# A change to a kernel

A Trainium2 kernel in raw Bass. Each change is traced through the code before it is run; then its result is given, and at the end why.

## The inputs

From the reference program:

~~~python
kernel_name = 'mk_metaformer_d1_conv_nhwc768_r4_41262d'
~~~

The reference program's inputs, by name, type and shape:

~~~text
x: float32 [4, 32, 32, 192]
L0_conv_Wq: float32 [192, 192]
L0_conv_bq: float32 [192]
L0_conv_Wk: float32 [192, 192]
L0_conv_bk: float32 [192]
L0_conv_Wv: float32 [192, 192]
L0_conv_bv: float32 [192]
L0_conv_Wp: float32 [192, 192]
L0_conv_bp: float32 [192]
L0_conv_rel_h: float32 [63, 16]
L0_conv_rel_w: float32 [63, 16]
L0_ffn_w1: float32 [768, 192]
L0_ffn_b1: float32 [768]
L0_ffn_alpha_w1: float32 [768]
L0_ffn_alpha_a1: float32 [192]
L0_ffn_w2: float32 [192, 768]
L0_ffn_b2: float32 [192]
L0_ffn_alpha_w2: float32 [192]
L0_ffn_alpha_a2: float32 [768]
~~~

## The kernel

This version passes the check below. Parts that the changes do not touch are left out, as marked.

~~~python
from contextlib import ExitStack
import concourse.bass as bass
from concourse import mybir
F32 = mybir.dt.float32
F16 = mybir.dt.float16
BF16 = mybir.dt.bfloat16
ALU = mybir.AluOpType
ACT = mybir.ActivationFunctionType
AX_X = mybir.AxisListType.X
P = 128
BATCH, GRID, C = 4, 32, 192
SEQ = GRID * GRID
TOKENS = BATCH * SEQ
NH = 12
HD = C // NH
QUAD = 4
NQUAD = NH // QUAD
QC = QUAD * HD
UNITS = BATCH * NQUAD
REL = 2 * GRID - 1
HALF = C // 2
GROUP = 512
TILES = GROUP // P
GROUPS = TOKENS // GROUP
HID = 768
HT = HID // P
KT = SEQ // P
SLOT = 32
PER = 8
CHUNKS = GRID // PER
BLK = GRID // 2
MAGIC = 1.5 * 2.0 ** 23
QN, QP = -8.0, 7.0
def need(eng, sem, value):
    if not isinstance(value, int) or value > 0:
        eng.wait_ge(sem, value)
class Group:
    def __init__(self, it, s):
        self.it, self.s, self.n = it, s, it * 2 + s
        self.first = isinstance(it, int) and self.n == 0
        self.last = isinstance(it, int) and self.n == GROUPS - 1
# ... lines 42 to 47 left out
class Phase:
# ... lines 49 to 55 left out
    def sb(self, name, shape, dt):
        return self.stack.enter_context(self.nc.sbuf_tensor(f"{self.name}_{name}", shape, dt))
    def ps(self, name, shape, dt):
        return self.stack.enter_context(self.nc.psum_tensor(f"{self.name}_{name}", shape, dt))
    def sem(self, name):
        return self.stack.enter_context(self.nc.semaphore(f"{self.name}_{name}"))
# ... lines 62 to 69 left out
class Keep:
    def __init__(self, nc, stack, name):
        self.nc, self.stack, self.name = nc, stack, name
    sb, sem = Phase.sb, Phase.sem
class Operands(Keep):
# ... lines 75 to 78 left out
    A_AT, MAX_ROW, B_AT = 4 * HD, 4 * HD + 2 * BLK, 4 * HD + 2 * BLK + 2
# ... lines 80 to 82 left out
    def __init__(self, nc, stack, kept, qk_dram, v_dram, bias_dram):
# ... lines 84 to 89 left out
        self.max_zeroed = self.sem("max_zeroed")
        self.consts, self.const_step, self.hot_out = self.sem("consts"), self.sem("const_step"), self.sem("hot_out")
        self.hot_copied = self.sem("hot_copied")
        self.loaded = [self.sem(f"loaded{i}") for i in range(3)]
        self.q_in, self.q_spread = ([self.sem(f"{n}{i}") for i in range(2)] for n in ("q_in", "q_spread"))
# ... lines 95 to 101 left out
        first = self.mix_q[0][:, :, :, :].bitcast(F32).rearrange("p v j t -> p (v j t)")
        self.full_area, first = first[:, 0:6 * GROUP], first[:, 6 * GROUP:]
        self.diff_area, self.weight_area = first[:, 0:CHUNKS * PER * P], first[:, CHUNKS * PER * P:]
        self.bias_stored = [self.sem(f"bias_stored{i}") for i in range(3)]
        self.image0_stored = self.sem("image0_stored")
    def make_consts(self, pool, hot_a, hot_b, parity):
# ... lines 108 to 117 left out
        rows, cols = [[-1, BLK], [0, BLK]], [[0, BLK], [-1, BLK]]
# ... lines 119 to 125 left out
        for tile, at, n, pattern in marks:
# ... lines 127 to 132 left out
    def load_hot(self, sp, hot_a, hot_b, parity):
        sp.wait_ge(self.consts, 3)
        for pair in range(QUAD // 2):
            for half in range(2):
                dst = self.mix_k[0][self.MAX_ROW:self.B_AT, 2 * pair:2 * pair + 2, half * GROUP:(half + 1) * GROUP]
                sp.dma_start(dst, parity[:, :, :]).then_inc(self.hot_out, 16)
        rows = []
        for part in range(2):
            rows += [(slice(self.A_AT + part, self.MAX_ROW, 2), hot_a, BLK), (slice(self.B_AT + part, P, 2), hot_b, BLK - 1)]
        for at, hot, n in rows:
            sp.dma_start(self.mix_k[0][at, :, :], hot[0:n, :].unsqueeze(1).to_broadcast([n, QUAD, SEQ])).then_inc(self.hot_out, 16)
    def load_zeros(self, sp, parity):
        for row in range(2):
            dst = self.mix_q[0][self.MAX_ROW + row:self.MAX_ROW + row + 1, :, :, :].rearrange("p v j t -> p (v j t)").rearrange("p (n t) -> p n t", t=GROUP)
            sp.dma_start(dst, parity[row:row + 1, 1 - row, :].unsqueeze(1).to_broadcast([1, dst.shape[1], GROUP])).then_inc(self.hot_out, 16)
# ... lines 148 to 151 left out
    def zero_max(self, pool, i):
        rows = self.mix_q[i][self.MAX_ROW:self.B_AT, :, :, :].bitcast(F32).rearrange("p v j t -> p (v j t)")
        pool.memset(rows, 0.0).then_inc(self.max_zeroed, 1)
    def load_kv(self, sp, image, i):
        for r, part in enumerate((0, 1, 0, 1)):
            sp.dma_start(self.mix_k[i][r:self.A_AT:4, :, :].rearrange("p j t -> p (j t)"), self.q_or_k(image, i, 1, part)).then_inc(self.loaded[i], 16)
        sp.dma_start(self.v_u[i][:, :, :, :].rearrange("p k h e -> p k (h e)"),
                     self.v_dram[bass.ds(image, 1), :, :, i * QUAD * SLOT:(i + 1) * QUAD * SLOT].rearrange("b p k e -> (b p) k e")).then_inc(self.loaded[i], 16)
    def loads_of(self, buf, images):
        return 16 * (self.N_LOADS * images - (4 if buf < 2 else 0))
    def load_first_q(self, sp, i):
        for r, part in enumerate((0, 0, 1, 1)):
# ... lines 164 to 166 left out
    def q_or_k(self, image, i, which, part):
        chunk, half = ((which, i), (2, which))[i == 2]
        src = self.qk_dram[bass.ds(image, 1), chunk, part, half * QC:(half + 1) * QC, :]
        return src.rearrange("b (d j) t -> (b d) (j t)", d=HD)
    def load_q(self, sp, image, i):
        for r, part in enumerate((0, 0, 1, 1)):
            src = self.q_or_k(image, i, 0, part).unsqueeze(1).to_broadcast([HD, self.VARIANTS, QUAD * SEQ])
            sp.dma_start(self.mix_q[i][r:self.A_AT:4, :, :, :].rearrange("p v j t -> p v (j t)"), src).then_inc(self.loaded[i], 16)
    def load_bias(self, sp, u, i):
# ... lines 176 to 178 left out
        for part in range(2):
            for at, n, fill in ((self.A_AT, BLK, a_parts), (self.B_AT, BLK - 1, b_parts)):
                rows = slice(at + part, at + 2 * n, 2)
                for variant, t, first in fill:
                    src = self.bias_dram[bass.ds(u, 1), part, t, first * QUAD:(first + n) * QUAD, :]
                    src = src.rearrange("u (r j) q -> (u r) (j q)", j=QUAD)
                    if fill is a_parts and variant == 3:
                        sp.dma_start(self.mix_q[i][rows, 3:5, :, :].rearrange("p v j t -> p v (j t)"),
                                     src.unsqueeze(1).to_broadcast([n, 2, QUAD * SEQ])).then_inc(self.loaded[i], 16)
# ... lines 188 to 201 stand in the diff
        widths = [TILES * C] * self.YRING + [TILES * C] * 2 + [TILES * C // 2] * 2 + [TILES * 6, TILES * 2, TILES, 4 * TILES] * 2 + [TILES, TILES, P // 2, HT]
        assert sum(widths) <= rest.shape[1]
        places, at = [], 0
        for n in widths:
            places.append(rest[:, at:at + n])
# ... lines 207 to 215 left out
        ring = rest[:, 2 * TILES * C:4 * TILES * C]
        self.o_turned, self.o_inv_rows, self.o_last = (ring[:, i * GROUP:(i + 1) * GROUP] for i in range(3))
        self.o_inv = self.sb("o_inv", [P, GROUP // SLOT], F32)
        self.zeroed, self.ident_made, self.pool_consts = (self.sem(n) for n in ("zeroed", "ident_made", "pool_consts"))
        self.proj_done, self.y_done, self.stats_done, self.aggr_done, self.eps_done, self.pow_done, self.scaled_pow, self.newton = (
            self.sem(n) for n in ("proj_done", "y_done", "stats_done", "aggr_done", "eps_done", "pow_done", "scaled_pow", "newton"))
        self.yn_done, self.yr_done, self.yq_done, self.t_done, self.res_done = (
            self.sem(n) for n in ("yn_done", "yr_done", "yq_done", "t_done", "res_done"))
# ... lines 224 to 251 stand in the diff
        dve.wait_ge(self.proj_done, g.n + 1)
        need(dve, self.res_done, g.n - self.YRING + 1)
        dve.tensor_tensor(y_g[:, :, :], p_ps[:, :, 0:C], self.x_in[g.s][:, :, :], ALU.add).then_inc(self.y_done, 1)
        dve.wait_ge(self.y_done, g.n + 1)
# ... lines 256 to 269 left out
    def normalise(self, dve, g):
# ... lines 271 to 282 left out
        last.then_inc(self.yn_done, 1)
        dve.wait_ge(self.yn_done, g.n + 1)
        dve.tensor_scalar(self.y_r[:, :, :], self.y_n[:, :, :], MAGIC, MAGIC + QP, ALU.add, ALU.min).then_inc(self.yr_done, 1)
        dve.wait_ge(self.yr_done, g.n + 1)
# ... lines 287 to 293 stand in the diff
class RelTables(Keep):
    def __init__(self, nc, stack, ops, rel_h, rel_w):
        super().__init__(nc, stack, "rt")
        tables = [ops.row_table, self.sb("col_table", [P, 2 * GRID * P], F16)]
        self.tab = [x[:, :].rearrange("p (h a m) -> p h a m", h=2, a=GRID) for x in tables]
        self.diff = [ops.diff_area[:, c * PER * P:(c + 1) * PER * P].rearrange("p (n m) -> p n m", m=P) for c in range(CHUNKS)]
        self.rel_made, self.diff_done, self.tab_hi, self.tab_lo = (self.sem(n) for n in ("rel_made", "diff_done", "tab_hi", "tab_lo"))
# ... lines 301 to 303 left out
        self.rel = [self.sb(f"rel{t}", [P, REL, QUAD], F32) for t in range(2)]
        self.rel_rows = [self.sb(f"rel_rows{t}", [P, REL], F32) for t in range(2)]
        self.own2 = self.sb("own2", [P, P // QUAD, QUAD], F32)
        self.own = self.sb("own", [P, QUAD], F32)
        self.mask_step, self.rel_in, self.own_made = (self.sem(n) for n in ("mask_step", "rel_in", "own_made"))
    def make_mask(self, pool):
# ... lines 310 to 312 left out
        pool.affine_select(out=own2[:, :, :], in_=own2[:, :, :], compare_op=ALU.not_equal, fill=1.0, base=0,
                           pattern=[[-QUAD, P // QUAD], [-1, QUAD]], channel_multiplier=1).then_inc(mask_step, 1)
    def load(self, sp):
        for t, src in enumerate((self.rel_h, self.rel_w)):
            for part in range(2):
                sp.dma_start(self.rel_rows[t][part * QC:(part + 1) * QC, :], src.unsqueeze(1).to_broadcast([HD, QUAD, REL])).then_inc(self.rel_in, 16)
# ... lines 319 to 340 left out
    def make_high(self, act, c):
        act.wait_ge(self.diff_done, c + 1)
        act.activation(self.table_part(c, 0), self.diff[c % CHUNKS][:, :, :], ACT.Copy).then_inc(self.tab_hi, 1)
    def make_low(self, dve, c):
        dve.wait_ge(self.tab_hi, c + 1)
        dve.tensor_tensor(self.table_part(c, 1), self.diff[c % CHUNKS][:, :, :], self.table_part(c, 0), ALU.subtract).then_inc(self.tab_lo, 1)
def phase_project(nc, x, wq, bq, wk, bk, wv, bv, tables, ops, prepare, qk_dram, v_dram):
    with Phase(nc, "pr") as ph:
# ... lines 349 to 369 left out
        weights_in = ph.sem("weights_in")
        zeroed, ident_made, consts_made, pool_consts = (ph.sem(n) for n in ("zeroed", "ident_made", "consts_made", "pool_consts"))
        x_loaded = [ph.sem(f"x_loaded{s}") for s in range(2)]
        stored = [ph.sem(f"stored{s}") for s in range(2)]
        stats_done, aggr_done, eps_done, pow_done = (ph.sem(n) for n in ("stats_done", "aggr_done", "eps_done", "pow_done"))
        newton, xn_done, xt_ready, t_done = (ph.sem(n) for n in ("newton", "xn_done", "xt_ready", "t_done"))
        qk_done, v_done, f32_done, hi_done, lo_done, v_out = (
            ph.sem(n) for n in ("qk_done", "v_done", "f32_done", "hi_done", "lo_done", "v_out"))
# ... lines 378 to 384 left out
        def _(sp):
            def load(g):
                sp.dma_start(x_in[g.s][:, :, :], x_v[bass.ds(g.n, 1), :, :, :].rearrange("n p t c -> (n p) t c")).then_inc(x_loaded[g.s], 16)
# ... lines 388 to 393 left out
            def emit(g):
# ... lines 395 to 397 left out
                image = g.it
                for c in range(3):
                    sp.wait_ge(hi_done, g.n * 3 + c + 1)
                    sp.wait_ge(lo_done, g.n * 3 + c + 1)
                    dst = qk_dram[bass.ds(image, 1), c, :, :, g.s * GROUP:(g.s + 1) * GROUP]
                    sp.dma_start(dst.rearrange("b h r t -> (b r) h t"), parts[g.s][:, c, :, :]).then_inc(stored[g.s], 16)
                    for half, quad in (((0, 0), (1, 1)), (), ((0, 2),))[c]:
                        for part in range(2):
                            sp.dma_start(ops.q_parts[quad][part * QC:(part + 1) * QC, bass.ds(image, 1), g.s * GROUP:(g.s + 1) * GROUP],
                                         parts[g.s][half * QC:(half + 1) * QC, c, part:part + 1, :]).then_inc(stored[g.s], 16)
                sp.wait_ge(v_out, g.n + 1)
                sp.dma_start(v_dram[bass.ds(image, 1), :, g.s * TILES:(g.s + 1) * TILES, :].rearrange("b p t e -> (b p) t e"),
                             v_st[g.s][:, :, :, :].rearrange("p t h e -> p t (h e)")).then_inc(stored[g.s], 16)
            each_group(sp, emit)
            for s in range(2):
                sp.wait_ge(stored[s], 16 * per_group * (GROUPS // 2))
        @block.gpsimd
        def _(pool):
            make_identity(pool, ident, zeroed, ident_made)
            pool.memset(eps[:, :], 1e-6).then_inc(pool_consts, 1)
            pool.memset(half_neg[:, :], -0.5).then_inc(pool_consts, 1)
            pool.wait_ge(pool_consts, 2)
# ... lines 420 to 438 left out
        def _(dve):
            def measure(g):
                x_g, st, mv, rs = x_in[g.s], stats[g.s], meanvar[g.s], rstd[g.s]
                dve.wait_ge(x_loaded[g.s], (g.it + 1) * 16)
# ... lines 443 to 466 left out
            dve.memset(s_qk[:, 1:2], HD ** -0.5).then_inc(consts_made, 1)
            dve.memset(s_qk[QC:P, 2:3], HD ** -0.5).then_inc(consts_made, 1)
# ... lines 469 to 553 left out
def phase_rel_bias(nc, tables, bias_dram, ops, prepare):
# ... lines 555 to 559 left out
    with Phase(nc, "rb") as ph:
# ... lines 561 to 563 left out
        mm_done, hi_done, lo_done = (ph.sem(n) for n in ("mm_done", "hi_done", "lo_done"))
        stored, stages = ops.bias_stored, len(ops.bias_stored)
        by_column = [m[:, :, :].rearrange("p j t -> p (j t)").rearrange("p (C c b R r) -> p b C R c r", C=2, c=BLK, b=BATCH, R=2) for m in ops.mix_k[1:]]
        q_turned = ph.sem("q_turned")
# ... lines 568 to 572 left out
        def _(pool):
            def turn_queries(quad):
                if quad >= 2:
                    pool.wait_ge(mm_done, (work.index((quad - 2, 1)) + 1) * chunks)
                q = q_parts[quad][:, :, :].rearrange("p b (R C r c) -> p b C R c r", R=2, C=2, r=BLK)
                for half in range(2):
                    for image in range(BATCH):
                        pool.tensor_copy(by_column[quad % 2][:, image, half, :, :, :], q[:, image, half, :, :, :]).then_inc(q_turned, 1)
                pool.wait_ge(q_turned, (quad + 1) * 2 * BATCH)
# ... lines 582 to 587 left out
        def _(sp):
# ... lines 589 to 593 left out
            sp.wait_ge(tables.tab_lo, 2 * CHUNKS)
# ... lines 595 to 603 left out
        def _(pe):
            for i, (quad, t) in enumerate(work):
                q = q_parts[quad][:, :, :].rearrange("p b (R C r c) -> p b R C r c", R=2, C=2, r=BLK)
                for ch in range(chunks):
                    k = i * chunks + ch
                    if t == 1 and ch * PER % BLK == 0:
                        pe.wait_ge(q_turned, (quad * 2 + ch * PER // BLK + 1) * BATCH)
                    if i == work.index((0, 1)):
                        pe.wait_ge(tables.tab_lo, CHUNKS + ch + 1)
# ... lines 613 to 621 left out
        def spots(i, t, ch):
            half, first = divmod(ch * PER, BLK)
# ... lines 624 to 638 left out
        def _(act):
            def store(i):
                quad, t = work[i]
                act.wait_ge(hi_done, (i + 1) * chunks)
                act.wait_ge(lo_done, (i + 1) * chunks)
                first = 1 if quad == 0 else 0
                dst = bias_dram.rearrange("(b g) h t r q -> g h t r b q", g=NQUAD)
                if first:
                    for part in range(2):
                        act.dma_start(dst[quad, part, t][:, 0:first, :], stage[i % stages][:, part, 0:first, :]).then_inc(ops.image0_stored, 16)
                for part in range(2):
                    act.dma_start(dst[quad, part, t][:, first:, :], stage[i % stages][:, part, first:, :]).then_inc(stored[i % stages], 16)
# ... lines 651 to 668 left out
        def _(dve):
            for c in LOW_LEFT:
                tables.make_low(dve, c)
            for i, (quad, t) in enumerate(work):
# ... lines 673 to 680 left out
                if i in SPREAD_AFTER:
                    dve.wait_ge(ops.q_in[0], 16 * 4)
                    dve.wait_ge(prep.scaled, 1)
                    dve.wait_ge(tables.tab_lo, 2 * CHUNKS)
                    for variant in SPREAD_AFTER[i]:
                        dve.tensor_copy(ops.variant_of_q(0, variant), ops.variant_of_q(0, 0)).then_inc(ops.q_spread[0], 1)
def phase_attention(nc, ops, ffn_in, wt, out_dram):
    STEPS = 2 * KT
# ... lines 689 to 692 left out
    LEAD = 3
    SRING, RRING = 3, 2
    Q_BY_ACT, Q_BY_POOL = (1, 2), (3, 4)
    with Phase(nc, "at") as ph:
        mix_q, mix_k, v_u, ident16 = ops.mix_q, ops.mix_k, ops.v_u, ops.ident16
        MAX_ROW, TILE_ORDER = ops.MAX_ROW, ops.TILE_ORDER
        consts, loaded = ops.consts, ops.loaded
        neg_max = [ph.sb(f"neg_max{h}", [P, QUAD // 2, TILES, SLOT], F16) for h in range(2)]
        o_sb = [ph.sb(f"o_sb{i}", [P, GROUP], F32) for i in range(2)]
# ... lines 702 to 708 left out
        s_filled, s_taken, max_spread, pv_done = (ph.sem(n) for n in ("s_filled", "s_taken", "max_spread", "pv_done"))
        row_scored, reduced, neg_cleared = ph.sem("row_scored"), ph.sem("reduced"), ph.sem("neg_cleared")
        o_out, sums_turned, inv_done, inv_spread, norm_done = (
            ph.sem(n) for n in ("o_out", "sums_turned", "inv_done", "inv_spread", "norm_done"))
        o_stored = ffn_in.o_stored
        block = ph.block()
        class Unit:
            def __init__(self, u, image, static):
                self.u, self.image, self.buf = u, image, static % 3
                self.quad = static % NQUAD
                self.turn = image
                self.first, self.last = isinstance(u, int) and u == 0, isinstance(u, int) and u == UNITS - 1
            def after(self, k):
                static = self.buf + k
                return Unit(self.u + k, self.image + static // 3, static)
        BEFORE_FIRST = Unit(-1, -1, -1)
        def each_unit(eng, emit):
            for u in range(UNITS):
                emit(Unit(u, u // NQUAD, u))
# ... lines 728 to 730 left out
        TURN_IN = ((2 * KT - LEAD) % STEPS, KT - LEAD)
# ... lines 732 to 736 left out
        for u in range(UNITS):
            for n in range(STEPS):
                for j in range(QUAD):
                    use_of["scores", u * STEPS + n, j] = len(use_of)
                for half in (1, 0):
                    if n == TURN_IN[half] and (half == 1 or u + 1 < UNITS):
                        use_of["turn", u * 2 + 1 if half else (u + 1) * 2] = len(use_of)
        def turn_use(unit, half):
            return use_of["turn", unit.u * 2 + half]
# ... lines 746 to 752 stand in the diff
            return (unit.u * 2 + half) * len(SPREADS) + [variant < last for first, last in SPREADS].index(True) + 1
        @block.gpsimd
        def _(pool):
            def spread_max(unit, half):
                rows = mix_q[unit.buf][MAX_ROW:MAX_ROW + 2, :, :, half * GROUP:(half + 1) * GROUP]
                pool.wait_ge(s_taken, turn_use(unit, half) + 1)
                pool.tensor_copy(rows[:, 0, 1::2, :], rows[:, 0, 0::2, :]).then_inc(max_spread, 1)
                pool.wait_ge(max_spread, spreads_done(unit, half, 0))
                for first, last in SPREADS[1:]:
                    pool.tensor_copy(rows[:, first:last, :, :], rows[:, 0:1, :, :].to_broadcast([2, last - first, QUAD, GROUP])).then_inc(max_spread, 1)
# ... lines 763 to 770 stand in the diff
                pool.tensor_copy(ops.variant_of_q(1, variant), ops.variant_of_q(1, 0)).then_inc(ops.q_spread[1], 1)
            spread_max(Unit(0, 0, 0), 0)
            def emit(unit):
                if unit.first:
                    pool.wait_ge(ops.image0_stored, 16 * 4)
                    for stored in ops.bias_stored:
                        pool.wait_ge(stored, 32 * 2)
                if unit.u + 2 < UNITS:
                    need(pool, pv_done, unit.u * STEPS)
                    ops.zero_max(pool, unit.after(2).buf)
                if not unit.first:
                    pool.wait_ge(max_spread, spreads_done(unit, 0, ops.VARIANTS - 1))
                    pool.wait_ge(ops.max_zeroed, min(unit.u + 2, UNITS - 1))
                    normalise(unit.after(-1), 1)
                    pool.wait_ge(norm_done, unit.u * 2)
                if unit.u == UNITS - 2:
# ... lines 787 to 793 left out
                    spread_max(unit.after(1), 0)
            each_unit(pool, emit)
            ffn_in.inverse_std(pool, FIRST, wt.inv_a1)
        @block.sync
# ... lines 798 to 805 stand in the diff
            sp.wait_ge(ops.bias_stored[0], 32 * 2)
            ops.load_bias(sp, 1, 1)
            ffn_in.load_wp(sp)
            def emit(unit):
                nxt = unit.after(2)
                if unit.first:
                    for stored in ops.bias_stored:
                        sp.wait_ge(stored, 32 * 2)
                if nxt.u < UNITS:
                    need(sp, pv_done, unit.u * STEPS)
                    ops.load_q(sp, nxt.image, nxt.buf)
                    ops.load_kv(sp, nxt.image, nxt.buf)
                if not unit.first:
                    store(unit.after(-1), 1)
                if nxt.u < UNITS:
                    ops.load_bias(sp, nxt.u, nxt.buf)
# ... lines 822 to 828 stand in the diff
                store(unit, 0)
            each_unit(sp, emit)
            sp.wait_ge(ffn_in.y_done, 1)
            ffn_in.load(sp, FIRST.after(2))
        @block.tensor
        def _(pe):
            def score_row(unit, at):
                owner, i = (unit, at) if at < ROWS else (unit.after(1), at - ROWS)
                j, qt = i // TILES % QUAD, i // (ROWS // 2) * TILES + i % TILES
                count = unit.u * ROWS + at
                need(pe, reduced, count - RRING + 1)
                for variant, first, n in ops.SEGMENTS:
                    last = pe.matmul(r_ps[count % RRING][:, first // GROUP, first % GROUP:first % GROUP + n],
                                     mix_q[owner.buf][:, variant, j, qt * P:(qt + 1) * P],
                                     mix_k[owner.buf][:, j, first:first + n], start=True, stop=True)
                last.then_inc(row_scored, 1)
            def turn(unit, half):
                use = turn_use(unit, half)
                pe.wait_ge(reduced, unit.u * ROWS + (half + 1) * (ROWS // 2))
                need(pe, s_taken, use - SRING + 1)
                for pair in range(QUAD // 2):
                    last = pe.transpose(max_rows(use)[:, pair, :], neg_max[half][:, pair, :, :].rearrange("p t e -> p (t e)"), ident16[:, :])
                last.then_inc(s_filled, 1)
            def scores(unit, n, j):
                half, kt = n // KT, TILE_ORDER[n % KT]
                use = use_of["scores", unit.u * STEPS + n, j]
                need(pe, s_taken, use - SRING + 1)
# ... lines 856 to 858 left out
            def weigh(unit, n):
# ... lines 860 to 862 left out
                pe.wait_ge(s_taken, use_of["scores", step, QUAD - 1] + 1)
                if at == 0:
                    need(pe, o_out, unit.u * 2 + half)
                for j in range(QUAD):
                    last = pe.matmul(o_ps[j * SLOT:(j + 1) * SLOT, :], v_u[unit.buf][:, kt, j, :], probs[n % PRING][:, j, :],
                                     start=(at == 0), stop=(at == KT - 1), tile_position=(0, j * SLOT))
# ... lines 869 to 873 left out
            for n in range(STEPS):
# ... lines 875 to 877 left out
                if n == TURN_IN[0]:
                    turn(Unit(0, 0, 0), 0)
            def emit(unit):
                nxt = unit.after(1)
                for n in range(STEPS):
# ... lines 883 to 886 left out
                    if ROWS in todo and unit.first:
# ... lines 888 to 893 left out
                    for j in range(QUAD):
                        scores(unit, n, j)
                        for at in todo[ROWS_BEFORE[j]:ROWS_BEFORE[j + 1]]:
                            score_row(unit, at)
                        part = (n - PROJECT_FROM) * 2 + j // 2
# ... lines 899 to 905 stand in the diff
                                last.then_inc(ffn_in.proj_done, 1)
                    if n == TURN_IN[1]:
                        turn(unit, 1)
                    if n == TURN_IN[0] and not unit.last:
# ... lines 910 to 912 left out
                    elif not unit.first:
                        weigh(unit.after(-1), STEPS + n - LAG)
            each_unit(pe, emit)
            last = Unit(UNITS - 1, BATCH - 1, UNITS - 1)
# ... lines 917 to 919 left out
        def _(act):
            def exps(unit, n):
                step = unit.u * STEPS + n
                need(act, pv_done, step - PRING + 1)
                for j in range(QUAD):
# ... lines 925 to 927 left out
            def row_max_in(unit, half):
                use = turn_use(unit, half)
                act.wait_ge(s_filled, use + 1)
                rows = mix_q[unit.buf][MAX_ROW:MAX_ROW + 2, 0, 0::2, half * GROUP:(half + 1) * GROUP]
                for t in range(TILES):
                    last = act.activation(rows[:, :, t * P:(t + 1) * P], max_rows(use)[t * SLOT:t * SLOT + 2, :, :], ACT.Copy)
# ... lines 934 to 940 stand in the diff
                act.activation(ffn_in.o_last[:, :], o_ps[:, :], ACT.Copy).then_inc(ffn_in.last_out, 1)
            def emit(unit):
                for n in range(STEPS):
                    exps(unit, n)
                    if n == TURN_IN[1]:
                        row_max_in(unit, 1)
                    if n == TURN_IN[0] and not unit.last:
                        row_max_in(unit.after(1), 0)
                    if n == O_AT[0] and not unit.first:
# ... lines 950 to 956 left out
            for stored in ops.bias_stored:
                act.wait_ge(stored, 32 * 2)
# ... lines 959 to 961 left out
        def _(dve):
            def reduce_row(unit, at):
# ... lines 964 to 967 left out
                need(dve, row_scored, count + 1)
# ... lines 969 to 972 left out
            def turn_sums(unit, half):
                dve.wait_ge(o_out, unit.u * 2 + half + 1)
                dve.transpose(turned[:, :], o_sb[half][:, :]).then_inc(sums_turned, 1)
            def invert(unit, half):
# ... lines 977 to 979 left out
                dve.reciprocal(inv[:, :], blocks[:, :, HD]).then_inc(inv_done, 1)
                dve.wait_ge(inv_done, count)
                need(dve, norm_done, count - 1)
                dve.transpose(inv_rows[:, :].rearrange("p (b c) -> p b c", c=SLOT),
                              inv[:, :].unsqueeze(2).to_broadcast([P, GROUP // SLOT, SLOT])).then_inc(inv_spread, 1)
# ... lines 985 to 1007 left out
class Weights(Keep):
    def __init__(self, nc, stack, w1, aw1, aa1, w2, aw2, aw2_cols, aa2, b2):
# ... lines 1010 to 1020 left out
        self.zeroed, self.ident_made, self.params_in, self.chained, self.turned, self.copied, self.quantised = (
            self.sem(n) for n in ("zeroed", "ident_made", "params_in", "chained", "turned", "copied", "quantised"))
        self.links, self.scaled = 0, self.sem("scaled")
        self.aw2_sb, self.inv_w2 = self.sb("aw2_sb", [HALF, 2], F32), self.sb("inv_w2", [HALF, 2], F32)
    def place(self, ops):
        area, lens = ops.weight_area, (HT * C, HID, C, HT, HT, C, C)
        assert sum(lens) <= area.shape[1]
        places = []
        for n in lens:
            places.append(area[:, 0:n])
            area = area[:, n:]
# ... lines 1032 to 1044 left out
    def load(self, sp):
        w1, aw1, aa1, w2, aw2, aw2_cols, aa2, b2 = self.dram
        for dst, src in ((self.w1_f[:, :, :], w1.rearrange("(t p) c -> p t c", p=P)), (self.w2_f[:, :, :], w2.rearrange("(h p) c -> p h c", h=2)),
# ... lines 1048 to 1050 left out
            sp.dma_start(dst, src).then_inc(self.params_in, 16)
# ... lines 1052 to 1055 left out
    def invert(self, dve):
        dve.wait_ge(self.params_in, 16 * 8)
# ... lines 1058 to 1078 left out
        for at, edge, limit, op in ((0, 10.0, QP, ALU.min), (1, -10.0, QN, ALU.max)):
# ... lines 1080 to 1111 left out
def phase_ffn(nc, ffn_in, wt, att_dram, out):
    with Phase(nc, "ff") as ph:
        b1_sb, ident, YRING, y, y_q = ffn_in.b1_sb, ffn_in.ident, ffn_in.YRING, ffn_in.y, ffn_in.y_q
        params_in, att_loaded, N_PARAMS, o_stored = ffn_in.params_in, ffn_in.att_loaded, ffn_in.N_PARAMS, ffn_in.o_stored
# ... lines 1116 to 1125 left out
        p_ps = ph.ps("p_ps", [P, TILES, 256], F32)
# ... lines 1127 to 1129 left out
        lowest_made, magic_made, yt_ready = (ph.sem(n) for n in ("lowest_made", "magic_made", "yt_ready"))
        stored = [ph.sem(f"stored{s}") for s in range(2)]
        h_done, gelu_done, round_done, bound_done, hq_done = (
            ph.sem(n) for n in ("h_done", "gelu_done", "round_done", "bound_done", "hq_done"))
        f_done, scaled = ph.sem("f_done"), ph.sem("scaled")
        last_f_done, last_scaled, last_res = (ph.sem(n) for n in ("last_f_done", "last_scaled", "last_res"))
        last_f = [p_ps[:, 0, 0:C], p_ps[:, 2, 0:C], h_ps[0][:, 0:C], h_ps[1][:, 0:C]]
        block = ph.block()
        out_v = out.rearrange("(n t p) c -> n p t c", t=TILES, p=P)
        half_h = HT // 2
        @block.sync
        def _(sp):
            def store(g):
# ... lines 1143 to 1151 stand in the diff
                    ffn_in.load(sp, g.after(2))
                if not (g.first or g.after(-1).first):
                    store(g.after(-2))
            each_group(sp, emit)
            store(LAST.after(-1))
            for pair in range(2):
                tiles = slice(2 * pair, 2 * pair + 2)
                sp.wait_ge(last_res, pair + 1)
                sp.dma_start(out_v[LAST.n, :, tiles, :], res[LAST.s][:, tiles, :]).then_inc(stored[LAST.s], 16)
            for s in range(2):
                sp.wait_ge(stored[s], 16 * (GROUPS // 2 + (1 if s == LAST.s else 0)))
        @block.gpsimd
        def _(pool):
            pool.wait_ge(ffn_in.last_spread, 1)
            pool.tensor_tensor(out=ffn_in.o_last[:, :], in0=ffn_in.o_last[:, :], in1=ffn_in.o_inv_rows[:, :], op=ALU.mult).then_inc(ffn_in.last_normed, 1)
# ... lines 1167 to 1172 left out
        def _(dve):
            def invert_last():
                blocks = ffn_in.o_turned[:, :].rearrange("p (b c) -> p b c", c=SLOT)
                dve.wait_ge(ffn_in.last_out, 1)
                dve.transpose(ffn_in.o_turned[:, :], ffn_in.o_last[:, :]).then_inc(ffn_in.last_turned, 1)
                dve.wait_ge(ffn_in.last_turned, 1)
                dve.reciprocal(ffn_in.o_inv[:, :], blocks[:, :, HD]).then_inc(ffn_in.last_inverted, 1)
                dve.wait_ge(ffn_in.last_inverted, 1)
                dve.transpose(ffn_in.o_inv_rows[:, :].rearrange("p (b c) -> p b c", c=SLOT),
                              ffn_in.o_inv[:, :].unsqueeze(2).to_broadcast([P, GROUP // SLOT, SLOT])).then_inc(ffn_in.last_spread, 1)
            def stage_b(g, hf):
# ... lines 1184 to 1187 left out
                if hf == 0:
                    need(dve, f_done, g.n - 1)
                dve.tensor_scalar(hid_q[g.s][:, part, :], hid_i[:, part, :], lowest[:, 0:1], None, ALU.max).then_inc(hq_done, 1)
            def stage_c(g):
# ... lines 1192 to 1195 left out
                need(dve, stored[g.s], g.it * 16)
# ... lines 1197 to 1201 left out
            ffn_in.residual(dve, FIRST.after(1), p_ps)
            def emit(g):
                if not g.last:
                    ffn_in.normalise(dve, g.after(1))
# ... lines 1206 to 1212 stand in the diff
                if not g.first:
                    stage_c(g.after(-1))
            def finish_last():
                s = LAST.s
                dve.wait_ge(stored[s], LAST.it * 16)
# ... lines 1218 to 1227 left out
        def _(act):
            act.wait_ge(magic_made, 1)
            act.wait_ge(params_in, 16 * N_PARAMS)
            def take_turned(g):
                act.wait_ge(t_done, g.n + 1)
                need(act, h_done, (g.n - 1) * HT)
                act.activation(y_t[g.s][:, :, :], t_ps[0:HALF, :, :], ACT.Copy).then_inc(yt_ready, 1)
            take_turned(FIRST)
            def emit(g):
                need(act, round_done, g.n * 2)
# ... lines 1238 to 1240 left out
                need(act, bound_done, g.n * 2)
# ... lines 1242 to 1244 left out
                    act.activation(hid_r[:, part, :], hid[:, part, :], ACT.Identity, bias=magic[:, 0:1], scale=wt.inv_a2).then_inc(round_done, 1)
                if not g.last:
                    take_turned(g.after(1))
            each_group(act, emit)
# ... lines 1249 to 1259 stand in the diff
                need(pe, yt_ready, g.n)
                for t in range(TILES):
                    for h in range(2):
                        last = pe.transpose(t_ps[0:HALF, h, t * P:(t + 1) * P], y_q[g.s][:, t, h * HALF:(h + 1) * HALF], ident[:, :])
                last.then_inc(t_done, 1)
            def hidden(g):
                pe.wait_ge(yt_ready, g.n + 1)
                for t in range(HT):
                    need(pe, gelu_done, g.n * HT + t - 2)
# ... lines 1269 to 1271 left out
            def second(g):
                need(pe, scaled, g.n)
# ... lines 1274 to 1280 left out
            pe.wait_ge(params_in, 16 * N_PARAMS)
            turn(FIRST)
            project(FIRST.after(1))
            def emit(g):
# ... lines 1285 to 1291 left out
                if not (g.first or g.after(1).last):
                    second(g.after(-1))
            def second_last():
                pe.wait_ge(y_done, GROUPS)
                pe.wait_ge(gelu_done, GROUPS * HT)
# ... lines 1297 to 1304 left out
                            last.then_inc(last_f_done, 1)
            each_group(pe, emit)
            second_last()
def build(nc, a, out):
# ... lines 1309 to 1315 stand in the diff
        ffn_in = FfnInputs(nc, kept, mix_q0, a["x"], a["Wp"], a["bp"], a["b1"], att_dram)
        with ExitStack() as attending:
            ops = Operands(nc, attending, mix_q0, qk_dram, v_dram, bias_dram)
            weights.place(ops)
# ... lines 1320 to 1323 left out
            phase_attention(nc, ops, ffn_in, weights, att_dram)
        phase_ffn(nc, ffn_in, weights, att_dram, out)
def kernel(**inputs):
# ... lines 1327 to 1332 left out
    for name, value in inputs.items():
# ... lines 1334 to 1337 left out
        if short in ("Wq", "Wk", "bq", "bk"):
            value = value.reshape(-1, NQUAD, QUAD, HD).swapaxes(2, 3).reshape(value.shape)
# ... lines 1340 to 1354 left out
~~~

## The check

Each version is built for the chip and then run in the instruction-level simulator with its race detector on. The run must end, and the outputs must be finite and agree with the reference within bounds. A version can fail by a data race, a semaphore race, a deadlock, NaN or inf, wrong values, a read of memory that it has not written, or a refusal by the build. The simulator fills memory that was never written with NaN and refuses most reads of bytes that still belong to an earlier tile.

## Change 1, to the kernel above

~~~diff
--- before.py
+++ after.py
@@ -188,14 +188,16 @@
                         continue
                     sp.dma_start(self.mix_q[i][rows, variant, :, :].rearrange("p j t -> p (j t)"), src).then_inc(self.loaded[i], 16)
 class FfnInputs(Keep):
-    N_PARAMS = 2 + NH
+    CHUNKS = ((0, P), (P, C - P))
+    N_PARAMS = 2 + len(CHUNKS)
+    STORES = QUAD
     YRING = 4
     def __init__(self, nc, stack, area, x, wp, bp, b1, att_dram):
         super().__init__(nc, stack, "fi")
         self.wp, self.bp, self.b1, self.att_dram = wp, bp, b1, att_dram
         self.x_v = x.rearrange("(n t p) c -> n p t c", t=TILES, p=P)
-        self.wp_sb = self.sb("wp_sb", [P, NQUAD, C], F32)
-        area, x_len, att_len = area[:, :, :, :].bitcast(F32).rearrange("p v j t -> p (v j t)"), TILES * C, NQUAD * GROUP
+        self.wp_sb = self.sb("wp_sb", [P, len(self.CHUNKS), C], F32)
+        area, x_len, att_len = area[:, :, :, :].bitcast(F32).rearrange("p v j t -> p (v j t)"), TILES * C, len(self.CHUNKS) * GROUP
         self.x_in = [area[:, s * x_len:(s + 1) * x_len].rearrange("p (t c) -> p t c", c=C) for s in range(2)]
         self.att = [area[:, 2 * x_len + s * att_len:2 * x_len + (s + 1) * att_len].rearrange("p (g t) -> p g t", t=GROUP) for s in range(2)]
         rest = area[:, 2 * (x_len + att_len):]
@@ -224,28 +226,32 @@
         self.o_stored = [self.sem(f"o_stored{s}") for s in range(2)]
         self.last_out, self.last_turned, self.last_inverted, self.last_spread, self.last_normed = (
             self.sem(n) for n in ("last_out", "last_turned", "last_inverted", "last_spread", "last_normed"))
-        self.params_in, self.wp_zeroed = self.sem("params_in"), self.sem("wp_zeroed")
+        self.params_in = self.sem("params_in")
         self.x_loaded = [self.sem(f"x_loaded{s}") for s in range(2)]
         self.att_loaded = [self.sem(f"att_loaded{s}") for s in range(2)]
-    def clear(self, pool):
-        pool.memset(self.wp_sb[:, :, :], 0.0).then_inc(self.wp_zeroed, 1)
     def load_biases(self, sp):
         sp.dma_start(self.b1_sb[:, :], self.b1).then_inc(self.params_in, 16)
     def load_wp(self, sp):
-        sp.wait_ge(self.wp_zeroed, 1)
-        sp.dma_start(self.wp_sb[HD:HD + 1, 0, :], self.bp.rearrange("(o c) -> o c", o=1)).then_inc(self.params_in, 16)
-        for quad in range(NQUAD):
-            for head in range(QUAD):
-                r = (quad * QUAD + head) * HD
-                sp.dma_start(self.wp_sb[head * SLOT:head * SLOT + HD, quad, :], self.wp[r:r + HD, :]).then_inc(self.params_in, 16)
+        rest = C - P
+        sp.dma_start(self.wp_sb[rest:rest + 1, 1, :], self.bp.rearrange("(o c) -> o c", o=1)).then_inc(self.params_in, 16)
+        for i, (first, n) in enumerate(self.CHUNKS):
+            sp.dma_start(self.wp_sb[0:n, i, :], self.wp[first:first + n, :]).then_inc(self.params_in, 16)
     def make_consts(self, pool):
         make_identity(pool, self.ident, self.zeroed, self.ident_made)
         pool.memset(self.eps[:, :], 1e-5).then_inc(self.pool_consts, 1)
         pool.memset(self.half_neg[:, :], -0.5).then_inc(self.pool_consts, 1)
-        pool.wait_ge(self.pool_consts, 2)
-    def project_part(self, pe, g, p_ps, t, quad):
-        return pe.matmul(p_ps[:, t, 0:C], self.att[g.s][:, quad, t * P:(t + 1) * P], self.wp_sb[:, quad, :],
-                         start=(quad == 0), stop=(quad == NQUAD - 1))
+        for s in range(2):
+            pool.wait_ge(self.pool_consts, 2 + s)
+            pool.memset(self.att[s][C - P:C - P + 1, 1, :], 1.0).then_inc(self.pool_consts, 1)
+        pool.wait_ge(self.pool_consts, 4)
+    def project_part(self, pe, g, p_ps, t, chunk):
+        rows = (P, C - P + 1)[chunk]
+        return pe.matmul(p_ps[:, t, 0:C], self.att[g.s][0:rows, chunk, t * P:(t + 1) * P], self.wp_sb[0:rows, chunk, :],
+                         start=(chunk == 0), stop=(chunk == 1))
+    def store_heads(self, sp, n, half, quad, o):
+        for j in range(QUAD):
+            at = (quad * QUAD + j) * HD
+            sp.dma_start(self.att_dram[n, at:at + HD, :], o[j * SLOT:j * SLOT + HD, :]).then_inc(self.o_stored[half], 16)
     def residual(self, dve, g, p_ps):
         st, mv, y_g = self.stats[g.s], self.meanvar[g.s], self.y[g.n % self.YRING]
         dve.wait_ge(self.x_loaded[g.s], (g.it + 1) * 16)
@@ -287,7 +293,8 @@
         need(dve, self.t_done, g.n - 1)
         dve.tensor_scalar(self.y_q[g.s][:, :, :], self.y_r[:, :, :], MAGIC + QN, -MAGIC, ALU.max, ALU.add).then_inc(self.yq_done, 1)
     def load(self, sp, g):
-        sp.dma_start(self.att[g.s][:, :, :], self.att_dram[bass.ds(g.n, 1), :, :, :].rearrange("n p g t -> (n p) g t")).then_inc(self.att_loaded[g.s], 16)
+        for i, (first, n) in enumerate(self.CHUNKS):
+            sp.dma_start(self.att[g.s][0:n, i, :], self.att_dram[g.n, first:first + n, :]).then_inc(self.att_loaded[g.s], 16)
         sp.dma_start(self.x_in[g.s][:, :, :], self.x_v[bass.ds(g.n, 1), :, :, :].rearrange("n p t c -> (n p) t c")).then_inc(self.x_loaded[g.s], 16)
 def first_row(c):
     return GRID - (c % CHUNKS + 1) * PER
@@ -746,7 +753,7 @@
         def max_rows(use):
             return s_ps[use % SRING][:, 0:QUAD // 2 * P // 2].bitcast(F16).rearrange("p (g q) -> p g q", g=QUAD // 2)
         p_ps = r_ps[0][:, :, :].rearrange("p h (t c) -> p (h t) c", c=256)
-        PROJECT_FROM, PARTS = TURN_IN[1] + 1, [(t, quad) for t in range(TILES) for quad in range(NQUAD)]
+        PROJECT_FROM, PARTS = TURN_IN[1] + 1, [(t, chunk) for t in range(TILES) for chunk in range(2)]
         HEAD_AT = INVERT_AT[1] + 1
         SPREADS = ((0, 1), (1, 3), (3, 5))
         def spreads_done(unit, half, variant):
@@ -763,8 +770,6 @@
             def normalise(unit, half):
                 pool.wait_ge(inv_spread, unit.u * 2 + half + 1)
                 pool.tensor_tensor(out=o_sb[half][:, :], in0=o_sb[half][:, :], in1=inv_rows[:, :], op=ALU.mult).then_inc(norm_done, 1)
-            ffn_in.clear(pool)
-            pool.wait_ge(ffn_in.wp_zeroed, 1)
             ops.zero_max(pool, 1)
             pool.wait_ge(ops.q_in[1], 16 * 4)
             for variant in Q_BY_POOL:
@@ -798,8 +803,7 @@
         def _(sp):
             def store(unit, half):
                 sp.wait_ge(norm_done, unit.u * 2 + half + 1)
-                dst = out_dram[bass.ds(unit.image * 2 + half, 1), :, unit.quad, :].rearrange("n p t -> (n p) t")
-                sp.dma_start(dst, o_sb[half][:, :]).then_inc(o_stored[half], 16)
+                ffn_in.store_heads(sp, unit.image * 2 + half, half, unit.quad, o_sb[half])
             ops.copy_hot(sp)
             ops.load_kv(sp, 0, 1)
             sp.wait_ge(ops.bias_stored[2], 32)
@@ -822,7 +826,7 @@
                 if unit.u == UNITS - 2:
                     sp.wait_ge(pv_done, unit.u * STEPS)
                     for stored in o_stored:
-                        sp.wait_ge(stored, 16 * unit.u)
+                        sp.wait_ge(stored, 16 * ffn_in.STORES * unit.u)
                     ffn_in.load_biases(sp)
                     ffn_in.load(sp, FIRST)
                     ffn_in.load(sp, FIRST.after(1))
@@ -899,7 +903,8 @@
                         if unit.last and j % 2 == 0 and 0 <= part < len(PARTS):
                             if part == 0:
                                 pe.wait_ge(ffn_in.params_in, 16 * ffn_in.N_PARAMS)
-                                pe.wait_ge(ffn_in.att_loaded[0], 16)
+                                pe.wait_ge(ffn_in.att_loaded[0], 32)
+                                pe.wait_ge(ffn_in.pool_consts, 4)
                                 pe.wait_ge(reduced, UNITS * ROWS)
                             last = ffn_in.project_part(pe, FIRST, p_ps, *PARTS[part])
                             if part == len(PARTS) - 1:
@@ -934,7 +939,7 @@
                 last.then_inc(s_taken, 1)
             def take_out(unit, half):
                 act.wait_ge(pv_done, unit.u * STEPS + (half + 1) * KT)
-                need(act, o_stored[half], unit.u * 16)
+                need(act, o_stored[half], unit.u * ffn_in.STORES * 16)
                 act.activation(o_sb[half][:, :], o_ps[:, :], ACT.Copy).then_inc(o_out, 1)
             def take_last_out():
                 act.wait_ge(pv_done, UNITS * STEPS)
@@ -1143,9 +1148,9 @@
                 sp.wait_ge(res_done, g.n + 1)
                 sp.dma_start(out_v[bass.ds(g.n, 1), :, :, :].rearrange("n p t c -> (n p) t c"), res[g.s][:, :, :]).then_inc(stored[g.s], 16)
             sp.wait_ge(ffn_in.last_normed, 1)
-            sp.dma_start(att_dram[GROUPS - 1, :, NQUAD - 1, :], ffn_in.o_last[:, :]).then_inc(o_stored[1], 16)
+            ffn_in.store_heads(sp, GROUPS - 1, 1, NQUAD - 1, ffn_in.o_last)
             for at in o_stored:
-                sp.wait_ge(at, 16 * UNITS)
+                sp.wait_ge(at, 16 * ffn_in.STORES * UNITS)
             def emit(g):
                 if not (g.first or g.last or g.after(1).last):
                     sp.wait_ge(y_done, g.n + 1)
@@ -1206,7 +1211,7 @@
                 stage_b(g, 0)
                 if g.first:
                     dve.wait_ge(ffn_in.last_normed, 1)
-                    dve.wait_ge(o_stored[1], 16 * UNITS)
+                    dve.wait_ge(o_stored[1], 16 * ffn_in.STORES * UNITS)
                 if not (g.last or g.after(1).last):
                     ffn_in.residual(dve, g.after(2), p_ps)
                 stage_b(g, 1)
@@ -1249,11 +1254,11 @@
         @block.tensor
         def _(pe):
             def project(g):
-                pe.wait_ge(att_loaded[g.s], (g.it + 1) * 16)
+                pe.wait_ge(att_loaded[g.s], (g.it + 1) * 32)
                 need(pe, y_done, g.n)
                 for t in range(TILES):
-                    for quad in range(NQUAD):
-                        last = ffn_in.project_part(pe, g, p_ps, t, quad)
+                    for chunk in range(2):
+                        last = ffn_in.project_part(pe, g, p_ps, t, chunk)
                 last.then_inc(proj_done, 1)
             def turn(g):
                 pe.wait_ge(yq_done, g.n + 1)
@@ -1309,7 +1314,7 @@
     qk_dram = nc.dram_tensor("qk_parts", (BATCH, 3, 2, P, SEQ), F16).ap()
     v_dram = nc.dram_tensor("v_rows", (BATCH, P, KT, NH * SLOT), F32).ap()
     bias_dram = nc.dram_tensor("bias_parts", (UNITS, 2, 2, P, SEQ), F16).ap()
-    att_dram = nc.dram_tensor("att", (GROUPS, P, NQUAD, GROUP), F32).ap()
+    att_dram = nc.dram_tensor("att", (GROUPS, C, GROUP), F32).ap()
     with ExitStack() as kept:
         weights = Weights(nc, kept, a["w1"], a["alpha_w1"], a["alpha_a1"], a["w2"], a["alpha_w2"], a["alpha_w2_cols"], a["alpha_a2"], a["b2"])
         mix_q0 = kept.enter_context(nc.sbuf_tensor("op_mix_q0", [P, Operands.VARIANTS, QUAD, SEQ], F16))
~~~

### Trace

1. Hunks in order.
- FfnInputs: `CHUNKS`, `N_PARAMS`, `STORES`; `wp_sb` becomes [P, 2, C]; each `att` view shrinks from 3 to 2 planes of 512 floats, so `rest` starts earlier.
- `wp_zeroed` and `clear` go. `load_wp` becomes 3 DMAs. `make_consts` adds two one-row memsets. `project_part` runs over 2 chunks. `store_heads` is new.
- `load`: two DMAs on `att_loaded[s]`.
- `PARTS`: 8 entries instead of 12. Pool's clear and its wait go. sp's store uses `store_heads`.
- `o_stored` thresholds are multiplied by 4, in attention (sp, act) and in ffn (sp, dve).
- PE waits on `att_loaded[0]` 32 and `pool_consts` 4; ffn `project` waits (it+1)*32.
- `att_dram` becomes (GROUPS, C, GROUP).

2. Class body. `N_PARAMS = 2 + len(CHUNKS)` reads a class-level name directly, not from a comprehension, so it resolves to 4. The increments on `params_in` are b1 (1), bp (1) and two Wp chunks (2), 4 in all. `16 * N_PARAMS` = 64 is reached exactly. The old figure, 2 + 12 = 14, counts the same way.

3. Space in the area. mix_q[0] holds 5*4*1024 F16 values, 10240 floats per partition. The front takes 2*(768 + 1024) = 3584, which leaves 6656. `widths` sum to 3072 + 1536 + 768 + 104 + 78 = 5558, so the assert holds. The ring slice 1536:3072 still covers y slots 2 and 3. `wp_sb` shrinks.

4. Does `wp_sb` need zeroing now? Chunk 0 reads rows 0:128, all written by `self.wp[0:128]`. Chunk 1 reads rows 0:65: rows 0:64 come from `self.wp[128:192]` and row 64 from `bp` (`rest` = 64). The DMAs write disjoint bytes, so they need no order among themselves. Every row read is written, and PE waits for all of them through `params_in` 64. The removed wait guarded only the removed memset.

5. Layout of att. `store_heads` writes DRAM rows (quad*4+j)*16 to +16 from `o[j*32 : j*32+16]`. Quad 0 covers 0..63, quad 1 covers 64..127, quad 2 covers 128..191. All 192 rows of a group are written once. Wp rows used the same index, `(quad * QUAD + head) * HD`, in the old load. Chunk 0 pairs att rows 0..127 with Wp rows 0..127 and chunk 1 the rest, so the product is the same sum. Shapes: [16, 512] to [16, 512], and [n, 512] to [n, 512]. `g.n` is an integer, because `self.y[g.n % self.YRING]` already indexes a Python list with it.

6. The bias row. Formerly normalised row HD, sum times inverse, met bp. Now `att[s][64:65, 1, :]` is set to 1.0. Could a reload overwrite it? `load` writes `[0:64, 1, :]` for chunk 1, so row 64 stays for all groups of the slot. Chunk 0 is another free range.

7. When may pool write that row? The bytes belong to mix_q[0], used last by unit 9 (buf 9 % 3 = 0). The call of `make_consts` is in the left-out lines 787-793 under `if unit.u == UNITS - 2`, so its wait is not visible. The printed counterpart on sp waits `pv_done` at 10*STEPS before `ffn_in.load`. No refill of buffer 0 follows, since unit 12 does not exist and `nxt.u < UNITS` blocks it. The printed lines give no conflicting access from unit 10 on; the earlier bound rests on an unseen line and is not guessed at.

8. Counting `pool_consts`. Eps and half_neg give 2. The wait is 2, memset to 3, wait 3, memset to 4, wait 4. Each wait can be met only by all the increments issued before it. PE waits 4 before its first projection. Later projections run on PE after that wait, and 4 also covers `att[1]`. Could PE block for ever? Pool reaches this at unit 10, and PE needs it in unit 11 at n = 6. Nothing in `make_consts` waits on that projection, so there is no cycle.

9. `att_loaded`. Each load adds 32 on its slot. Group 0 waits 32, group 2 waits 64, group 6 waits 128. Could load 2 mix with load 0 on slot 0? sp issues `load(FIRST.after(2))` after `y_done` 1, which needs `proj_done`, which followed PE's wait for 32. In ffn the load of g+2 follows `y_done` g.n+1, so the same holds up to group 7. The Trainium skill's DMA page warns that two DMAs in flight on one semaphore make intermediate counts meaningless; here only the full count of both is waited for, so that warning is met.

10. `o_stored`. Each store adds 4*16 = 64.
- `take_out` for unit u needs 64*u. At u = 0 there is no wait; at u = 1 it needs 64; at u = 11, 704. The store of unit u waits for `norm_done`, which follows that `take_out`, so no later DMA can fill the count.
- At unit 10 sp has issued half 0 of units 0..9 and, just before through `store(unit.after(-1), 1)`, half 1 of unit 9. Both semaphores reach 640 = 16*4*10.
- At the end, half 0 has 12 stores. Half 1 has 11 plus the one in ffn. Both reach 768, the value sp and dve wait for.
- Group 0, 1 and 2 loads read images 0 and 1, covered by 640. Loads of groups 6 and 7 come after the 768 waits.

11. The tail's `o_last`. Four DMAs read it; dve's residual for group 3 would overwrite y slot 3, inside the ring. `dve.wait_ge(o_stored[1], 16 * ffn_in.STORES * UNITS)` demands all four. Closed.

12. Projection in the last unit. `TURN_IN[1]` = 5, so PROJECT_FROM = 6, and parts 0..7 fall at n = 6..9, within 16 steps. `proj_done` fires on part 7. Two t values share a 2 KiB bank of `p_ps`. Does the start flag of t = 1 break t = 0? The Trainium skill's PSUM page says `first_mm` clears bits, not data; t = 0's two chunks finish before t = 1 starts, and `start=(chunk == 0)`, `stop=(chunk == 1)` frame each group. Reuse of r_ps[0] still waits `reduced` at UNITS*ROWS.

13. Legality. The matmul takes 65 or 128 rows from partition 0 for both operands, F32, 192 output columns, within a bank. The memset sits on SBUF at partition 64, one row, on GpSimd, and no PSUM is touched. DMAs on sp are same-dtype copies of F32.

14. Weighing. Counts, shapes, row coverage and reuse all agree. The riskiest new access is pool's memset into `att`, inside the old mix_q[0]. For its reader it is closed by `pe.wait_ge(ffn_in.pool_consts, 4)`; on the writing side it depends on the unseen start of `make_consts`. Nothing printed leads to a failure, so the forecast is that the version passes.

Verdict before the run: it passes the check (chance of passing: 88 in 100).

### Result

The version passed the check.

## Why change 1 passed

A near version failed with a data race:

~~~text
RaceCondition: Serialization hazard (Pool instruction with Q7 core 4 writing SBUF partitions 64-79 then Pool instruction with Q7 core 0 writing SBUF partitions 64-79): the earlier instruction is Pool instruction #256 and engine Pool is only synchronized with Pool instructions through #253 when the current instruction issues; two Q7 cores both reading, or both writing, the same 16 SBUF partitions at the same time can corrupt data and hang the Pool engine (seen on trn2 hardware). Make the Pool engine wait for the earlier instruction's completion before it issues the current one.
Earlier instruction:
[cut]
~~~

From that version to this one:

~~~diff
--- before.py
+++ after.py
@@ -242,4 +242,5 @@
         pool.memset(self.half_neg[:, :], -0.5).then_inc(self.pool_consts, 1)
         for s in range(2):
+            pool.wait_ge(self.pool_consts, 2 + s)
             pool.memset(self.att[s][C - P:C - P + 1, 1, :], 1.0).then_inc(self.pool_consts, 1)
         pool.wait_ge(self.pool_consts, 4)
~~~

The easiest place to break was `pool.memset(self.att[s][C - P:C - P + 1, 1, :], 1.0)`. Its operand starts at partition 64, so Q7 core 0 serves partition 64. The `eps` and `half_neg` memsets just before it take all rows of their tiles (`[:, :]`). If those tiles span 128 partitions from 0 (their shapes are not printed), core 4 serves 64-79 in them. Core 4 could then still be writing there while core 0 starts the new memset.

The line that prevents this is `pool.wait_ge(self.pool_consts, 2 + s)`. At s = 0 it waits for 2, the full count of both earlier memsets.

The near version lacks exactly that line. Its message names core 4 and then core 0, both writing 64-79, with Pool synchronized only through #253 while #256 is outstanding. Which memset #256 is cannot be read from the message. `eps` or `half_neg` is likely, since an `att` memset would use core 0.

The deciding rule comes from the message: two Q7 cores must not write the same 16 partitions at once. The settled counting of cores from the operand's start partition explains the pair. The skill's GPSIMD page adds that consecutive Pool instructions are no barrier between cores. At s = 1 both `att` memsets start at 64, so the core 4/core 0 pair does not arise between them. Whether the wait for 3 is needed was not run.

On a chip. No chip run of this version is shown, and a pass in the simulator leaves that open.

The trace in hindsight. The forecast was right, but the cause shown by the near run was never stated. Step 8 counted "The wait is 2, memset to 3, wait 3" only to show that the counts can be met. Step 13 noted "SBUF at partition 64, one row" only as legality. Step 14 picked the right memset, yet named PE's wait on `pool_consts` and the old use of `mix_q[0]`, not the shift of Q7 cores.

Recounted: 5558 of 6656 floats, `params_in` 64, `o_stored` 640 and 768, `att_loaded` 32 to 128, and parts 0..7 at n = 6..9 all agree.

Steps 7 and 14 place `make_consts` in left-out lines. The pass settles, for the simulator, the doubt about its start.

To carry over. When a change adds a Pool instruction whose operand starts at a nonzero partition, count the Q7 cores from that start and check that a wait or an explicit drain covers any earlier Pool instruction in which another core accesses the same 16 partitions in the same way, both reading or both writing.
